# A change to a kernel

A Trainium2 kernel in raw Bass. Each change is traced through the code before it is run; then its result is given, and at the end why.

## The inputs

From the reference program:

~~~python
kernel_name = 'mk_macaron_d1_jaxref_r4_d1dc18'
~~~

The reference program's inputs, by name, type and shape:

~~~text
L0_attn_x: float32 [16, 512, 256]
L0_attn_Wq: float32 [256, 256]
L0_attn_bq: float32 [256]
L0_attn_Wk: float32 [256, 256]
L0_attn_bk: float32 [256]
L0_attn_Wv: float32 [256, 256]
L0_attn_bv: float32 [256]
L0_attn_Wo: float32 [256, 256]
L0_attn_bo: float32 [256]
L0_ffn_sim_matrix: float32 [256, 16]
L0_ffn_gates: float32 [16]
L0_ffn_q_proj: float32 [16, 256, 64]
L0_ffn_k_proj: float32 [16, 256, 64]
L0_ffn_v_proj: float32 [16, 256, 64]
L0_ffn_o_proj: float32 [16, 64, 256]
~~~

## The kernel

This version passes the check below. Parts that the changes do not touch are left out, as marked.

~~~python
from contextlib import ExitStack
import concourse.bass as bass
from concourse import mybir
F32 = mybir.dt.float32
ALU = mybir.AluOpType
ACT = mybir.ActivationFunctionType
ds = bass.ds
P = 128
NB, T, D = 16, 512, 256
KC = D // P
TPB = T // P
TILES = NB * TPB
H, HD = 16, D // 16
HG = 4
GROUPS = H // HG
E, ED = 16, 64
QKV = 3 * ED
TOPK = 31
ROUNDS = (TOPK + 7) // 8
LAST = TOPK - 8 * (ROUNDS - 1) - 1
TH = 8 * (ROUNDS - 1) + LAST
PASSES = 2 * ROUNDS - 1
STEEP = 2.0 ** 80
MASKED = -1.0e30
BIG = 3.0e38
CTXW = HG * (HD + 1)
SPAN = 64
UNITS, PAIRS, QUADS = SPAN, SPAN // 2, SPAN // 4
TILE = SPAN // TPB
RING = 16
RINGX = 7
FIRST, LOOP, FINAL = -2, (2, 13), 17
SC, EV, TOP, NBIAS, REL, SUB, EXP, TR, PTE, PV, CT, CTT, CTX = 2, 3, 4, 6, 7, 8, 9, 16, 17, 18, 19, 20, 21
AT = {
    "a": {k: v - 2 * TILE for k, v in {
        "ctx_rec": 69, "ctx_norm": 71, "ctxT": 72, "x": 74, "x_mean": 75, "x_sq": 76, "x_rstd": 77, "h": 78,
        "hT": 79, "h_rinv": 79, "lg": 81, "shift": 82, "top": 83, "pair": 84, "repl": 85, "gate": 87,
        "gate_exp": 88, "gate_em": 89, "gate_sum": 90, "rw": 91, "rwT": 92, "rw_st": 93, "hs": 96, "qkv": 104,
        "qkT": 105, "sc": 107, "sc_max": 107, "sc_nmax": 109, "sc_exp": 110, "sc_rec": 111, "sc_norm": 112,
        "pT": 114, "rb2": 110, "attT": 116, "mix": 117, "y": 119, "out": 120,
    }.items()},
    "b": {k: v - SPAN for k, v in {
        "x_ld": -51, "x_sum": -48, "x_mean": -47, "x_sq": -46, "x_rstd": -45, "h": -44, "hT": -43, "h_rinv": -43,
        "lg": -41, "shift": -40, "top": -39, "pair": -38, "repl": -37, "gate": -34, "gate_exp": -33,
        "gate_em": -32, "gate_sum": -31, "rw": -30, "rwT": -29, "rw_st": -28, "hs": -24, "qkv": -16, "qkT": -15,
        "sc": -14, "sc_max": -13, "sc_nmax": -11, "sc_exp": -10, "sc_rec": -9, "sc_norm": -8, "pT": -6,
        "rb2": -10, "attT": -4, "mix": -3, "y": 0, "y_mean": 2, "y_sq": 3, "y_rstd": 4, "y_norm": 5, "xn": 8,
    }.items()},
}
PROJ = {"Q0": 57 - SPAN, "K0": 59 - SPAN, "V0": 61 - SPAN, "V1": 62 - SPAN, "Q1": 68 - SPAN, "K1": 70 - SPAN}
VMOVE = 7
FILLS = {
    "a": {k: (AT["a"][k], TILE, TILES) for k in ("ctxT", "x", "hT", "lg", "rwT", "qkT", "sc", "pT", "attT", "y")},
    "b": {k: (AT["b"][k], TILE, TILES) for k in ("hT", "lg", "rwT", "qkT", "sc", "pT", "attT", "y", "xn")}
    | {k: (s, SPAN, NB) for k, s in PROJ.items()},
}
CHUNKS = {(n, c): (AT[n]["hs"] + 2 * c, TILE, TILES) for n in "ab" for c in range(4)}
GROUPED = {n: (AT[n]["qkv"], TILE, TILES) for n in "ab"}
MIXES = {n: (AT[n]["mix"], TILE, TILES) for n in "ab"}
class Window:
    def __init__(self, v, lo, hi):
        self.v, self.lo, self.hi = v, lo, hi
    def count(self, k, c):
        return self.v * k + c if k else c
def due(w, j, slot, period, total):
    if (j - slot) % period:
        return None
    k, c = SPAN // period, (j - slot) // period
    lo, hi = k * w.lo + c, k * w.hi + c
    if hi < 0 or lo >= total:
        return None
    assert 0 <= lo and hi < total
    return w.count(k, c), c
def earlier(w, j, events):
    k_all = c_all = 0
    for slot, period, total in events:
        k, c = SPAN // period, -((slot - j) // period)
        lo, hi = k * w.lo + c, k * w.hi + c
        if hi <= 0:
            continue
        if lo >= total:
            c_all += total
        elif w.lo == w.hi:
            c_all += min(max(lo, 0), total)
        else:
            assert 0 <= lo and hi <= total
            k_all, c_all = k_all + k, c_all + c
    return w.count(k_all, c_all)
def fill(n, w, j):
    return earlier(w, j, FILLS[n].values())
def build(nc, x, wqk, bqk, wv, bv, wo, bo, sim, gates, wf, wof, out):
    with ExitStack() as ctx:
        def sb(name, *shape):
            return ctx.enter_context(nc.sbuf_tensor(name, list(shape), F32))
        def bank(name):
            return ctx.enter_context(nc.psum_tensor(name, [P, 512], F32))
        def sem(name):
            return ctx.enter_context(nc.semaphore(name))
# ... lines 99 to 103 left out
        keep = sb("keep", P, 2)
# ... lines 105 to 114 left out
        wqk_sb = sb("wqk_sb", P, 2 * KC, D)
        wv_sb = sb("wv_sb", P, KC, D)
        bias = sb("bias", P, 2, 2, 2)
        kbias = sb("kbias", P, 2)
        bv_col = sb("bv_col", P, KC)
        bo_row = sb("bo_row", 1, 2, D)
        xnT = sb("xnT", P, KC, T)
        QT = sb("QT", P, 2, 2, T)
        KT = sb("KT", P, 2, T)
        V = sb("V", P, TPB, H, 2 * HD)
        Vst = sb("Vst", P, TPB, D)
        S = sb("S", P, RING, T)
        W = sb("W", P, 2, T)
        M8 = sb("M8", P, RING, 8 * ROUNDS)
        NBI = sb("NBI", P, RING, 2)
        RL = sb("RL", P, 2, T)
# ... lines 131 to 135 left out
        ctxT = sb("ctxT", P, KC, P)
        x1r = sb("x1r", P, RINGX * D)
        RB = sb("RB", P, 2, 4, P)
        HS = sb("HS", P, 2, 4, KC, P)
# ... lines 140 to 142 left out
        xn = sb("xn", P, D)
        smy, mny, vsy, vey, rstdy, nmry = (sb(n, P, 1) for n in ("smy", "mny", "vsy", "vey", "rstdy", "nmry"))
        class Job:
            def __init__(self, n):
# ... lines 147 to 156 left out
                (self.sm, self.mn, self.vs, self.ve, self.rstd, self.nmr, self.ss, self.sg, self.rinv, self.na,
                 self.nv, self.gs, self.rgs, self.mxr, self.nm, self.rs, self.rrs) = (
                    sb(f"{k}_{n}", P, 1) for k in ("sm", "mn", "vs", "ve", "rstd", "nmr", "ss", "sg", "rinv", "na",
                                                   "nv", "gs", "rgs", "mxr", "nm", "rs", "rrs"))
                self.rwT = sb(f"rwT_{n}", E, P)
                self.qk = sb(f"qk_{n}", P, 2 * ED)
                self.v = sb(f"v_{n}", P, TPB, 2, ED)
                self.qT = sb(f"qT_{n}", ED, P)
                self.kT = sb(f"kT_{n}", ED, T)
                self.Sr = sb(f"Sr_{n}", P, T)
                self.PTf = sb(f"PTf_{n}", P, T)
                self.attT = sb(f"attT_{n}", P, P)
                self.rows = nc.dram_tensor(f"rows_{n}", (2, E, P), F32, kind="Internal").ap()
                self.F = bank(f"pF{n}")
                self.sem = {k: sem(f"{k}_{n}") for k in (
                    "full", "read", "x_in", "x_sum", "x_mean", "x_sq", "x_eps", "x_rstd", "x_bias", "h_norm", "h_sq",
                    "h_guard", "h_rinv", "shift", "top", "pair", "repl", "gate", "gate_exp", "gate_em", "gate_sum",
                    "gate_rec", "rw", "rw_st", "sc_max", "sc_nmax", "sc_exp", "sc_rec", "sc_norm")}
        jobs = {n: Job(n) for n in "ab"}
        jobs["a"].sem.update({k: sem(k) for k in ("ctx_rec", "ctx_norm", "out_st")})
        jobs["b"].sem.update({k: sem(k) for k in ("y_mean", "y_sq", "y_eps", "y_rstd", "y_bias", "xn_norm")})
        pST = [bank(f"pST{i}") for i in range(HG)]
        pO = bank("pO")
        pQ = bank("pQ")
        s_ld_sim, s_ld_wof, s_ld_att, s_ld_wo = (sem(n) for n in ("s_ld_sim", "s_ld_wof", "s_ld_att", "s_ld_wo"))
        s_ld_x = [sem(f"s_ld_x{t}") for t in range(TPB)]
        s_ld_wf = [sem(f"s_ld_wf{k}") for k in range(4)]
        LD_ATT = 5 * GROUPS + 4
# ... lines 185 to 194 left out
        s_hs, s_qk, s_qr, s_rb2, s_mix, s_yd = (sem(n) for n in ("s_hs", "s_qk", "s_qr", "s_rb2", "s_mix", "s_yd"))
        block = ctx.enter_context(nc.Block())
        def wait(eng, s, v):
            if not isinstance(v, int) or v > 0:
                eng.wait_ge(s, v)
        def held(eng, s, v):
            wait(eng, s, v)
            eng.sem_inc(s_passed[eng.engine], 1)
        def emit(eng, slot):
            for i in range(FIRST, LOOP[0]):
                for j in range(SPAN):
                    slot(Window(i, i, i), j)
            with eng.Fori(LOOP[0], LOOP[1] + 1) as i:
                for j in range(SPAN):
                    slot(Window(i, *LOOP), j)
            for i in range(LOOP[1] + 1, FINAL + 1):
                for j in range(SPAN):
                    slot(Window(i, i, i), j)
        def tile(J, key, w, j, ahead=0):
            return due(w, j + ahead, J.at[key], TILE, TILES) if key in J.at else None
        def chunk_no(w, j):
            return earlier(w, j, CHUNKS.values())
        def at_proj(key, w, j):
            return due(w, j, PROJ[key], SPAN, NB)
        x_t = x.rearrange("b (n p) d -> (b n) p d", p=P)
        out_t = out.rearrange("b (n p) d -> (b n) p d", p=P)
        @block.sync
        def _(sp):
# ... lines 223 to 231 left out
            for c in range(2):
                sp.dma_start(bias[:, c, 0, :], bqk[2 * c]).then_inc(s_ld_att, 16)
                sp.dma_start(bias[HD:P, c, 1, :], bqk[2 * c + 1, 0:P - HD, :]).then_inc(s_ld_att, 16)
            def late_loads():
                sp.dma_start(wof_sb[:], wof).then_inc(s_ld_wof, 16)
                for g in range(GROUPS):
                    c, odd = g // 2, g % 2
                    dst = wqk_sb[:].rearrange("p a (c h o d) -> p a c h o d", c=2, h=HG, o=2)
                    for a in range(2 * KC):
                        sp.dma_start(dst[:, a, c, :, odd, :],
                                     wqk[g, :, a, :].rearrange("p (h e) -> p h e", h=HG)[:, :, 0:HD]
                                     ).then_inc(s_ld_att, 16)
                    sp.dma_start(wv_sb[:, :, g * HG * HD:(g + 1) * HG * HD], wv[g]).then_inc(s_ld_att, 16)
                sp.dma_start(wo_sb[:], wo).then_inc(s_ld_wo, 16)
                sp.dma_start(bo_row[:, 0, :], bo).then_inc(s_ld_wo, 16)
                for k in range(KC):
                    sp.dma_start(bv_col[:, k:k + 1], bv[2 * k:2 * k + 2].rearrange("g m a -> (g m) a")
                                 ).then_inc(s_ld_wo, 16)
            def ffn(J, w, j):
                q = J.sem
                if at := tile(J, "x_ld", w, j):
                    t, c = at
                    if not (isinstance(t, int) and t < TPB):
                        held(sp, q["read"], fill("b", w, j + J.at["y"] - J.at["x_ld"] - SPAN) + 1)
                        held(sp, q["x_in"], 16 * t - 16 * TPB)
                        sp.dma_start(J.x[:, c % TPB, :], x_t[ds(t, 1)].rearrange("a p d -> (a p) d")).then_inc(q["x_in"], 16)
                if at := tile(J, "rw_st", w, j):
                    t, c = at
                    held(sp, q["read"], fill(J.n, w, j + J.at["rwT"] - J.at["rw_st"]) + 1)
                    if not (isinstance(t, int) and t < 2):
                        held(sp, s_mix, earlier(w, j + J.at["mix"] - J.at["rw_st"] - 2 * TILE, MIXES.values()) + 1)
                    sp.dma_start(J.rows[c % 2], J.rwT[:]).then_inc(q["rw_st"], 16)
                for k in range(4):
                    if at := tile(J, "hs", w, j, 3 - 2 * k):
                        t, c = at
                        held(sp, q["rw_st"], 16 * t + 16)
                        held(sp, s_hs, chunk_no(w, j + 3) - 1)
                        sp.dma_start(RB[:, k % 2, :, :].rearrange("p e t -> p (e t)"),
                                     J.rows[c % 2, 4 * k:4 * k + 4, :].rearrange("e t -> (e t)").partition_broadcast(P)
                                     ).then_inc(s_rb[k % 2], 16)
                        if k == 1 and isinstance(t, int) and (J.n, t) == ("b", 0):
                            late_loads()
                if at := tile(J, "rb2", w, j):
                    t, c = at
                    held(sp, q["rw_st"], 16 * t + 16)
                    held(sp, s_mix, earlier(w, j, MIXES.values()))
                    pairs = J.rows[c % 2].rearrange("(c o) t -> o c t", o=2)
                    for o in range(2):
                        sp.dma_start(RB2[o * ED:(o + 1) * ED, :, :], pairs[o].partition_broadcast(ED)
                                     ).then_inc(s_rb2, 16)
                if at := tile(J, "out", w, j):
                    t, c = at
                    held(sp, q["read"], fill("a", w, j + J.at["y"] - J.at["out"]) + 1)
                    sp.dma_start(out_t[ds(t, 1)].rearrange("a p d -> (a p) d"), y[:]).then_inc(q["out_st"], 16)
            def slot(w, j):
                for n in "ab":
                    ffn(jobs[n], w, j)
            emit(sp, slot)
            sp.wait_ge(jobs["a"].sem["out_st"], 16 * TILES)
        @block.tensor
        def _(pe):
            pe.wait_ge(s_cst, 3)
            pe.wait_ge(s_simsq, 1)
            for c in range(KC):
                mm = nc.tensor.matmul(pQ[:, 0:E], ones[:], simsq[:, c, :], start=c == 0, stop=c == KC - 1)
            mm.then_inc(s_simps, 1)
            pe.wait_ge(s_grec, 1)
            nc.tensor.matmul(pO[:, 0:E], ones[0:1, :], gate_row[:, 3, :], start=True, stop=True).then_inc(s_gps, 1)
            pe.wait_ge(s_simn, 1)
            pe.wait_ge(s_sig, 1)
            def turn_bias():
                pe.wait_ge(s_ld_wo, 64)
                for c in range(KC):
                    nc.tensor.matmul(pO[0:1, 0:D], bv_col[:, c:c + 1], wo_sb[:, c, :], start=c == 0, stop=False)
                nc.tensor.matmul(pO[0:1, 0:D], ones[0:1, 0:1], bo_row[:, 0, :], start=False, stop=True).then_inc(s_bop, 1)
            def ffn(J, w, j):
                q, F = J.sem, J.F
                n = fill(J.n, w, j)
                if at := tile(J, "ctxT", w, j):
                    t, c = at
                    wait(pe, q["read"], n)
                    pe.wait_ge(q["ctx_norm"], t + 1)
                    cn = ctxn[:].rearrange("p g h d -> p (g h d)")
                    for k in range(KC):
                        mm = nc.tensor.transpose(F[:, k * P:(k + 1) * P], cn[:, k * P:(k + 1) * P], ident[:])
                    mm.then_inc(q["full"], 1)
                if at := tile(J, "x", w, j):
                    t, c = at
                    wait(pe, q["read"], n)
                    pe.wait_ge(jobs["b"].sem["y_sq"], t + 1)
                    pe.wait_ge(s_bo, 1)
                    for k in range(KC):
                        nc.tensor.matmul(F[:, 0:D], ctxT[:, k, :], wo_sb[:, k, :], start=k == 0, stop=False)
                    nc.tensor.matmul(F[:, 0:D], ones[0:1, :], bo_row[:, 1, :], start=False, stop=False)
                    nc.tensor.matmul(F[:, 0:D], ident[:], x1r[:, ds((t % RINGX) * D, D)], start=False, stop=True
                                     ).then_inc(q["full"], 1)
                if at := tile(J, "hT", w, j):
                    t, c = at
                    wait(pe, q["read"], n)
                    pe.wait_ge(q["h_norm"], t + 1)
                    for k in range(KC):
                        mm = nc.tensor.transpose(F[:, k * P:(k + 1) * P], J.h[:, k * P:(k + 1) * P], ident[:])
                    mm.then_inc(q["full"], 1)
                if at := tile(J, "lg", w, j):
# ... lines 336 to 341 left out
                if at := tile(J, "rwT", w, j):
                    t, c = at
                    wait(pe, q["read"], n)
                    pe.wait_ge(q["rw"], t + 1)
                    nc.tensor.transpose(F[0:E, 0:P], J.rw[:], ident[:]).then_inc(q["full"], 1)
                if at := tile(J, "qkT", w, j):
                    t, c = at
                    wait(pe, q["read"], n)
                    held(pe, s_qr, earlier(w, j, GROUPED.values()))
                    for k in range(2):
                        mm = nc.tensor.transpose(F[0:ED, k * P:(k + 1) * P], J.qk[:, k * ED:(k + 1) * ED], ident[:])
                    mm.then_inc(q["full"], 1)
                if at := tile(J, "sc", w, j):
                    t, c = at
                    m = c % TPB
                    wait(pe, q["read"], n)
                    nc.tensor.matmul(F[:, 0:(m + 1) * P], J.qT[:], J.kT[:, 0:(m + 1) * P], start=True, stop=False)
                    nc.tensor.matmul(F[:, m * P:(m + 1) * P], ident[:], tri[:], start=False, stop=True
                                     ).then_inc(q["full"], 1)
                if at := tile(J, "pT", w, j):
                    t, c = at
                    wait(pe, q["read"], n)
                    pe.wait_ge(q["sc_norm"], t + 1)
                    for k in range(c % TPB + 1):
                        mm = nc.tensor.transpose(F[:, k * P:(k + 1) * P], J.Sr[:, k * P:(k + 1) * P], ident[:])
                    mm.then_inc(q["full"], 1)
                if at := tile(J, "attT", w, j):
                    t, c = at
                    wait(pe, q["read"], n)
                    for k in range(c % TPB + 1):
                        mm = nc.tensor.matmul(F[:, 0:P], J.v[:, k, :, :].rearrange("p o d -> p (o d)"),
                                              J.PTf[:, k * P:(k + 1) * P], start=k == 0, stop=k == c % TPB)
                    mm.then_inc(q["full"], 1)
                if at := tile(J, "y", w, j, 1):
                    t, c = at
                    if isinstance(t, int) and (J.n, t) == ("b", 0):
                        pe.wait_ge(s_half, 1)
                    wait(pe, q["read"], fill(J.n, w, j + 1))
                    pe.wait_ge(s_mix, earlier(w, j + 1, MIXES.values()))
                    for k in range(4):
                        nc.tensor.matmul(F[:, 0:D], mixT[:, k, :], wof_sb[:, k, :], start=k == 0, stop=False)
                if at := tile(J, "y", w, j):
                    t, c = at
                    for k in range(4, 8):
                        mm = nc.tensor.matmul(F[:, 0:D], mixT[:, k, :], wof_sb[:, k, :], start=False, stop=False)
                    mm.then_inc(s_yd, 1)
                    nc.tensor.matmul(F[:, 0:D], ident[:], J.x[:, c % TPB, :], start=False, stop=True
                                     ).then_inc(q["full"], 1)
                if at := tile(J, "xn", w, j):
                    t, c = at
                    wait(pe, q["read"], n)
                    pe.wait_ge(q["xn_norm"], t + 1)
                    for k in range(KC):
                        mm = nc.tensor.transpose(F[:, k * P:(k + 1) * P], xn[:, k * P:(k + 1) * P], ident[:])
                    mm.then_inc(q["full"], 1)
            def project(w, j):
                q, F = jobs["b"].sem, jobs["b"].F
                for c in range(2):
                    for i, key in enumerate((f"Q{c}", f"K{c}")):
                        if not at_proj(key, w, j):
                            continue
                        wait(pe, q["read"], fill("b", w, j))
                        for k in range(KC):
                            mm = nc.tensor.matmul(F[:], wqk_sb[:, i * KC + k, c * P:(c + 1) * P], xnT[:, k, :],
                                                  start=k == 0, stop=k == KC - 1)
                        mm.then_inc(q["full"], 1)
                    if at_proj(f"V{c}", w, j):
                        wait(pe, q["read"], fill("b", w, j))
                        for m in range(2):
                            for k in range(KC):
                                mm = nc.tensor.matmul(F[:, m * D:(m + 1) * D],
                                                      xnT[:, k, (2 * c + m) * P:(2 * c + m + 1) * P], wv_sb[:, k, :],
                                                      start=k == 0, stop=k == KC - 1)
                        mm.then_inc(q["full"], 1)
            def scores(n, c):
                m, g = c % QUADS // GROUPS, c % GROUPS
                for h in range(HG):
                    r = 32 * h
                    nc.tensor.matmul(pST[h][:], QT[r:r + 32, g // 2, g % 2, m * P:(m + 1) * P], KT[r:r + 32, g // 2, :],
                                     start=True, stop=True).then_inc(s_sc, 1)
            def group(J, w, j):
                for k in range(4):
                    if at := tile(J, "hs", w, j, -1 - 2 * k):
                        t, c = at
                        if k == 0:
                            wait(pe, s_qr, earlier(w, j, GROUPED.values()))
                        if isinstance(t, int) and (J.n, t) == ("b", 0):
                            pe.wait_ge(s_ld_wf[k], 16)
                        pe.wait_ge(s_hs, chunk_no(w, j))
                        for e in range(4):
                            for i in range(KC):
                                at = (4 * k + e) * QKV
                                mm = nc.tensor.matmul(pQ[:, 0:QKV], HS[:, k % 2, e, i, :], wf_sb[:, i, at:at + QKV],
                                                      start=k + e + i == 0, stop=(k, e, i) == (3, 3, 1))
                        mm.then_inc(s_qk, 1)
            def slot(w, j):
                for n in "ab":
                    ffn(jobs[n], w, j)
                if (w.lo, j) == (-1, 0):
                    turn_bias()
                    pe.wait_ge(s_ld_att, 16 * LD_ATT)
                project(w, j)
                if at := due(w, j, TR, 4, QUADS * NB):
                    n, c = at
                    pe.wait_ge(s_ev, w.count(SPAN, 4 * (c + 4)) if w.lo != w.hi else min(4 * (n + 4), UNITS * NB))
                    for h in range(HG):
                        pe.wait_ge(s_ex, w.count(SPAN, 4 * c + h + 1))
                        for k in range(TPB):
                            mm = nc.tensor.transpose(pST[h][:, k * P:(k + 1) * P],
                                                     S[:, (4 * c + h) % RING, k * P:(k + 1) * P], ident[:])
                        mm.then_inc(s_pt, 1)
                if at := due(w, j, CTT, 4, QUADS * NB):
                    n, c = at
                    pe.wait_ge(s_oc, n + 1)
                    nc.tensor.transpose(pO[:, P:2 * P], cT[:], ident[:]).then_inc(s_ot, 1)
                if at := due(w, j, SC, 4, QUADS * NB):
                    n, c = at
                    if c % QUADS in (0, 2):
                        key = "K0" if c % QUADS == 0 else "K1"
                        sl = PROJ[key] - SC - (c % QUADS) * 4 + j
                        pe.wait_ge(jobs["b"].sem["read"], fill("b", w, sl) + 1)
                    wait(pe, s_pe, w.count(SPAN, 4 * (c - 3)))
                    scores(n, c)
                if at := due(w, j, PV, 4, QUADS * NB):
                    n, c = at
                    g = c % GROUPS
                    if c % QUADS < GROUPS:
                        pe.wait_ge(s_vm, w.count(GROUPS, c // QUADS * GROUPS + g + 1))
                    wait(pe, s_o, n)
                    pe.wait_ge(s_pe, w.count(SPAN, 4 * (c + 1)))
                    for k in range(TPB):
                        for h in range(HG):
                            mm = nc.tensor.matmul(pO[32 * h:32 * h + 32, 0:P], V[:, k, HG * g + h, :],
                                                  PTs[:, h, k * P:(k + 1) * P], start=k == 0, stop=k == TPB - 1)
                    mm.then_inc(s_pv, 1)
                for n in "ab":
                    group(jobs[n], w, j)
            emit(pe, slot)
        @block.scalar
        def _(act):
            act.wait_ge(s_ld_sim, 32)
            nc.scalar.activation(gate_row[:, 1, :], gate_row[:, 0, :], ACT.Exp, scale=-1.0).then_inc(s_gexp, 1)
            act.wait_ge(s_gps, 1)
            nc.scalar.copy(sig[:], pO[:, 0:E]).then_inc(s_sig, 1)
            def ffn(J, w, j):
                q, F = J.sem, J.F
                if J.n == "b" and (at := tile(J, "x_sum", w, j)):
# ... lines 489 to 491 left out
                    else:
                        act.wait_ge(q["x_in"], 16 * t - 16 * TPB + 16)
                    nc.scalar.activation(J.junk[:], J.x[:, c % TPB, :], ACT.Copy, accum_out=J.sm[:]).then_inc(q["x_sum"], 1)
                if at := tile(J, "x_sq", w, j):
                    t, c = at
                    act.wait_ge(q["x_mean"], t + 1)
                    nc.scalar.activation(J.junk[:], J.x[:, c % TPB, :], ACT.Square, bias=J.mn[:], accum_out=J.vs[:]
                                         ).then_inc(q["x_sq"], 1)
                if at := tile(J, "h", w, j):
                    t, c = at
# ... lines 502 to 506 left out
                if at := tile(J, "gate_exp", w, j):
                    t, c = at
                    act.wait_ge(q["gate"], 7 * t + 7)
                    nc.scalar.activation(J.eg[:], J.RL[:], ACT.Exp, bias=J.nv[:]).then_inc(q["gate_exp"], 1)
                if at := tile(J, "gate_sum", w, j):
                    t, c = at
                    act.wait_ge(q["gate_em"], t + 1)
                    nc.scalar.activation(J.eg[:], J.em[:], ACT.Copy, accum_out=J.gs[:]).then_inc(q["gate_sum"], 1)
                if at := tile(J, "sc_exp", w, j):
                    t, c = at
# ... lines 517 to 520 left out
                if at := tile(J, "sc_norm", w, j):
# ... lines 522 to 525 left out
                if at := tile(J, "qkv", w, j):
# ... lines 527 to 531 left out
                if at := tile(J, "y_sq", w, j):
# ... lines 533 to 536 left out
                if at := tile(J, "y_norm", w, j):
# ... lines 538 to 541 left out
            def leave(J, w, j):
# ... lines 543 to 545 left out
                if tile(J, "ctxT", w, j):
# ... lines 547 to 552 left out
                if at := tile(J, "hT", w, j):
                    t, c = at
                    if not (isinstance(t, int) and t < 2):
                        act.wait_ge(s_hs, chunk_no(w, j + J.at["hs"] + 6 - J.at["hT"] - 2 * TILE) + 1)
                    act.wait_ge(q["full"], n)
                    nc.scalar.copy(J.hT[:, c % 2, :], F[:, 0:D]).then_inc(q["read"], 1)
                if at := tile(J, "lg", w, j):
                    t, c = at
                    act.wait_ge(q["h_rinv"], t + 1)
                    act.wait_ge(q["full"], n)
                    nc.scalar.activation(J.Lr[:], F[:, 0:E], ACT.Copy, scale=J.rinv[:]).then_inc(q["read"], 1)
                if at := tile(J, "rwT", w, j):
                    t, c = at
                    wait(act, q["rw_st"], 16 * t)
                    act.wait_ge(q["full"], n)
                    nc.scalar.copy(J.rwT[:], F[0:E, 0:P]).then_inc(q["read"], 1)
                if at := tile(J, "qkT", w, j):
                    t, c = at
                    m = c % TPB
                    act.wait_ge(q["full"], n)
                    nc.scalar.copy(J.qT[:], F[0:ED, 0:P])
                    nc.scalar.copy(J.kT[:, m * P:(m + 1) * P], F[0:ED, P:2 * P]).then_inc(q["read"], 1)
                if at := tile(J, "sc", w, j):
                    t, c = at
                    wide = (c % TPB + 1) * P
                    act.wait_ge(q["full"], n)
                    nc.scalar.copy(J.Sr[:, 0:wide], F[:, 0:wide]).then_inc(q["read"], 1)
                if at := tile(J, "pT", w, j):
                    t, c = at
                    wide = (c % TPB + 1) * P
                    act.wait_ge(q["full"], n)
                    nc.scalar.copy(J.PTf[:, 0:wide], F[:, 0:wide]).then_inc(q["read"], 1)
                if at := tile(J, "attT", w, j):
                    t, c = at
                    wait(act, s_mix, earlier(w, j, MIXES.values()))
                    act.wait_ge(q["full"], n)
                    nc.scalar.copy(J.attT[:], F[:, 0:P]).then_inc(q["read"], 1)
                if at := tile(J, "y", w, j):
                    t, c = at
                    if J.n == "a":
                        wait(act, q["out_st"], 16 * t)
                        act.wait_ge(q["full"], n)
                        nc.scalar.copy(y[:], F[:, 0:D]).then_inc(q["read"], 1)
                    else:
                        held(act, q["full"], n)
                        nc.scalar.activation(x1r[:, ds((t % RINGX) * D, D)], F[:, 0:D], ACT.Copy, accum_out=smy[:]
                                             ).then_inc(q["read"], 1)
                if at := tile(J, "xn", w, j):
                    t, c = at
                    m = c % TPB
                    act.wait_ge(q["full"], n)
                    nc.scalar.copy(xnT[:, :, m * P:(m + 1) * P], two).then_inc(q["read"], 1)
            def leave_projection(w, j):
                q, F = jobs["b"].sem, jobs["b"].F
                n = fill("b", w, j) + 1
                for c in range(2):
                    if at_proj(f"Q{c}", w, j):
                        act.wait_ge(q["full"], n)
                        nc.scalar.activation(QT[:, c, 0, :], F[:], ACT.Identity, scale=keep[:, 0:1], bias=bias[:, c, 0, 0:1])
                        nc.scalar.activation(QT[:, c, 1, :], F[:], ACT.Identity, scale=keep[:, 1:2], bias=bias[:, c, 1, 0:1]
                                             ).then_inc(q["read"], 1)
                    if at_proj(f"K{c}", w, j):
                        act.wait_ge(q["full"], n)
                        nc.scalar.activation(KT[:, c, :], F[:], ACT.Identity, bias=kbias[:, c:c + 1]).then_inc(q["read"], 1)
                    if at_proj(f"V{c}", w, j):
                        act.wait_ge(q["full"], n)
                        nc.scalar.copy(Vst[:, 2 * c:2 * c + 2, :], F[:].rearrange("p (n m) -> p n m", n=2)
                                       ).then_inc(q["read"], 1)
            def slot(w, j):
                if (w.lo, j) == divmod(AT["b"]["hs"], SPAN):
                    act.wait_ge(s_ld_wof, 16)
                    nc.scalar.mul(wof_sb[:], wof_sb[:], 0.5).then_inc(s_half, 1)
                if (w.lo, j) == (-1, 0):
                    act.wait_ge(s_bop, 1)
                    nc.scalar.copy(bo_row[:, 1, :], pO[0:1, 0:D]).then_inc(s_bo, 1)
                    act.wait_ge(s_kb, 1)
                if at := due(w, j, EV, 4, QUADS * NB):
                    n, c = at
                    wait(act, s_pt, w.count(SPAN, 4 * (c - 3)))
                    for h in range(HG):
                        act.wait_ge(s_sc, w.count(SPAN, 4 * c + h + 1))
                        nc.scalar.copy(S[:, (4 * c + h) % RING, :], pST[h][:]).then_inc(s_ev, 1)
                if at := due(w, j, PTE, 4, QUADS * NB):
                    n, c = at
                    wait(act, s_pv, n)
                    for h in range(HG):
                        act.wait_ge(s_pt, w.count(SPAN, 4 * c + h + 1))
                        nc.scalar.copy(PTs[:, h, :], pST[h][:]).then_inc(s_pe, 1)
                if at := due(w, j, REL, 1, UNITS * NB):
                    u, c = at
                    act.wait_ge(s_nb, w.count(PAIRS, c // 2 + 1))
                    wait(act, s_sub, w.count(SPAN, c - 1))
                    nc.scalar.activation(RL[:, c % 2, :], S[:, c % RING, :], ACT.Relu, bias=NBI[:, c % RING, 1:2],
                                         scale=-STEEP).then_inc(s_rl, 1)
                if at := due(w, j, EXP, 1, UNITS * NB):
                    u, c = at
                    act.wait_ge(s_sub, u + 1)
                    nc.scalar.activation(S[:, c % RING, :], S[:, c % RING, :], ACT.Exp, bias=NBI[:, c % RING, 0:1],
                                         scale=HD ** -0.5).then_inc(s_ex, 1)
                if at := due(w, j, CT, 4, QUADS * NB):
                    n, c = at
                    act.wait_ge(s_pv, n + 1)
                    nc.scalar.copy(cT[:], pO[:, 0:P]).then_inc(s_oc, 1)
                if at := due(w, j, CTX, 4, QUADS * NB):
                    n, c = at
                    g, m = c % GROUPS, c // GROUPS % 2
                    if g == 0 and not (isinstance(n, int) and n < 2 * GROUPS):
                        act.wait_ge(jobs["a"].sem["ctx_norm"], w.count(TPB, c // GROUPS - 1))
                    act.wait_ge(s_ot, n + 1)
                    nc.scalar.copy(ctxr[:, m, g, :].rearrange("p (h e) -> p h e", h=HG),
                                   pO[:, P:2 * P].rearrange("p (h e) -> p h e", h=HG)[:, :, 0:HD + 1]).then_inc(s_o, 1)
                for g in range(GROUPS):
                    if due(w, j, VMOVE + 4 * g, SPAN, NB):
                        nc.scalar.copy(V[:, :, HG * g:HG * (g + 1), 0:HD],
                                       Vst[:, :, g * HG * HD:(g + 1) * HG * HD].rearrange("p n (h d) -> p n h d", h=HG)
                                       ).then_inc(s_vm, 1)
                for n in "ab":
                    ffn(jobs[n], w, j)
                for n in "ab":
                    leave(jobs[n], w, j)
                leave_projection(w, j)
            emit(act, slot)
        @block.vector
        def _(dve):
            nc.vector.memset(bias[:], 0.0).then_inc(s_ini, 1)
            dve.wait_ge(s_ld_sim, 32)
            nc.vector.tensor_tensor(simsq[:], simn[:], simn[:], ALU.mult).then_inc(s_simsq, 1)
# ... lines 680 to 700 left out
            def ffn(J, w, j):
                q = J.sem
                if at := tile(J, "ctx_rec", w, j):
                    t, c = at
                    held(dve, s_o, GROUPS * t + GROUPS)
                    nc.vector.reciprocal(crec[:], ctxr[:, c % 2, :, :].rearrange("p g (h e) -> p g h e", h=HG)[:, :, :, HD]
                                         ).then_inc(q["ctx_rec"], 1)
                if at := tile(J, "top", w, j):
                    t, c = at
                    held(dve, q["shift"], t + 1)
                    nc.vector.max(J.v8[:], J.L[:]).then_inc(q["top"], 1)
                if at := tile(J, "repl", w, j):
                    t, c = at
                    held(dve, q["pair"], t + 1)
                    nc.vector.match_replace(J.R[:], J.mr8[:], J.L[:], -BIG).then_inc(q["repl"], 1)
                if at := tile(J, "sc_max", w, j):
                    t, c = at
# ... lines 718 to 720 left out
            def slot(w, j):
                if (w.lo, j) == (-1, 0):
                    dve.wait_ge(s_ld_att, 16 * LD_ATT)
                    nc.vector.tensor_tensor(kbias[:], bias[:, :, 0, 1], bias[:, :, 1, 1], ALU.add).then_inc(s_kb, 1)
                if at := due(w, j, TOP, 2, PAIRS * NB):
                    n, c = at
                    src = [S[:, (2 * c + i) % RING, :] for i in range(2)]
                    for k in range(PASSES):
                        for i in range(2):
                            m = M8[:, (2 * c + i) % RING, k // 2 * 8:k // 2 * 8 + 8]
                            if k == 0:
                                held(dve, s_ev, w.count(SPAN, 2 * c + i + 1))
                            else:
                                held(dve, s_tk, w.count(PAIRS * 2 * PASSES, c * 2 * PASSES + 2 * k + i - 1))
                            if k % 2 == 0:
                                nc.vector.max(m, src[i]).then_inc(s_tk, 1)
                            else:
                                nc.vector.match_replace(W[:, i, :], m, src[i], -BIG).then_inc(s_tk, 1)
                                src[i] = W[:, i, :]
                for n in "ab":
                    ffn(jobs[n], w, j)
# ... lines 742 to 758 left out
            def power(src, v1, v2, op1, op2, guarded, out, exponent, guard_ready, out_ready, t):
                ops = (op1,) if op2 is None else (op1, op2)
                nc.gpsimd.tensor_scalar(guarded[:], src[:], v1, v2, *ops).then_inc(guard_ready, 1)
                pool.wait_ge(guard_ready, t + 1)
                nc.gpsimd.tensor_tensor(out[:], guarded[:], exponent[:, 0:1], ALU.pow).then_inc(out_ready, 1)
            def ffn(J, w, j):
                q = J.sem
                if at := tile(J, "ctx_norm", w, j):
# ... lines 767 to 772 left out
                if at := tile(J, "x_mean", w, j):
# ... lines 774 to 778 left out
                    nc.gpsimd.tensor_scalar(J.mn[:], J.sm[:], -1.0 / D, None, ALU.mult).then_inc(q["x_mean"], 1)
                if at := tile(J, "x_rstd", w, j):
# ... lines 781 to 785 left out
                if at := tile(J, "h_rinv", w, j):
# ... lines 787 to 789 left out
                if at := tile(J, "shift", w, j):
                    t, c = at
                    pool.wait_ge(q["read"], fill(J.n, w, j + J.at["lg"] - J.at["shift"]) + 1)
                    nc.gpsimd.tensor_tensor(J.L[:], J.Lr[:], sig[:], ALU.subtract).then_inc(q["shift"], 1)
                if at := tile(J, "pair", w, j):
                    t, c = at
                    held(pool, q["top"], t + 1)
                    nc.gpsimd.tensor_copy(J.mr8[:, 0:2], J.v8[:, 0:2]).then_inc(q["pair"], 1)
                if at := tile(J, "gate", w, j):
# ... lines 799 to 810 left out
                if at := tile(J, "gate_em", w, j):
                    t, c = at
                    pool.wait_ge(q["gate_exp"], t + 1)
                    nc.gpsimd.tensor_tensor(J.em[:], J.eg[:], J.mk[:], ALU.mult).then_inc(q["gate_em"], 1)
                if at := tile(J, "rw", w, j):
# ... lines 816 to 819 left out
                    nc.gpsimd.tensor_scalar(J.rw[:], J.em[:], J.rgs[:], None, ALU.mult).then_inc(q["rw"], 1)
                for k in range(4):
                    if at := tile(J, "hs", w, j, -2 * k):
# ... lines 823 to 831 left out
                if at := tile(J, "sc_nmax", w, j):
                    t, c = at
                    held(pool, q["sc_max"], t + 1)
                    nc.gpsimd.tensor_scalar(J.nm[:], J.mxr[:], -ED ** -0.5, None, ALU.mult).then_inc(q["sc_nmax"], 1)
                if at := tile(J, "sc_rec", w, j):
                    t, c = at
                    pool.wait_ge(q["sc_exp"], t + 1)
                    nc.gpsimd.tensor_tensor(J.rrs[:], J.rs[:], minus_one[:, 0:1], ALU.pow).then_inc(q["sc_rec"], 1)
                if at := tile(J, "mix", w, j):
# ... lines 841 to 847 left out
                if at := tile(J, "y_mean", w, j):
                    t, c = at
                    held(pool, q["read"], fill("b", w, j + J.at["y"] - J.at["y_mean"]) + 1)
                    nc.gpsimd.tensor_scalar(mny[:], smy[:], -1.0 / D, None, ALU.mult).then_inc(q["y_mean"], 1)
                if at := tile(J, "y_rstd", w, j):
# ... lines 853 to 857 left out
            def slot(w, j):
                if at := due(w, j, NBIAS, 2, PAIRS * NB):
                    n, c = at
                    e = 2 * c % RING
                    pool.wait_ge(s_tk, w.count(PAIRS * 2 * PASSES, (c + 1) * 2 * PASSES))
                    nc.gpsimd.tensor_tensor(NBI[:, e:e + 2, :], M8[:, e:e + 2, 0:TH + 1:TH], edge[:], ALU.mult
                                            ).then_inc(s_nb, 1)
                if at := due(w, j, SUB, 1, UNITS * NB):
                    u, c = at
                    pool.wait_ge(s_rl, u + 1)
                    nc.gpsimd.tensor_tensor(S[:, c % RING, :], S[:, c % RING, :], RL[:, c % 2, :], ALU.subtract
                                            ).then_inc(s_sub, 1)
                for n in "ab":
                    ffn(jobs[n], w, j)
            emit(pool, slot)
def kernel(**inputs):
# ... lines 874 to 877 left out
    def heads(w):
        w = w.reshape(GROUPS, HG, HD, -1)
        w = np.concatenate([w, np.zeros_like(w)], axis=2)
        return w.reshape(GROUPS, P, -1)
    def by_chunk(w):
        return w.reshape(-1, P, w.shape[-1]).transpose(1, 0, 2)
# ... lines 884 to 900 left out
    args = [nc.dram_tensor(f"in_{k}", a.shape, mybir.dt.from_np(a.dtype), kind="ExternalInput").ap()
            for k, a in arrays.items()]
    out = nc.dram_tensor("out_y", (NB, T, D), F32, kind="ExternalOutput").ap()
# ... lines 904 to 907 left out
~~~

## The check

Each version is built for the chip and then run in the instruction-level simulator with its race detector on. The run must end, and the outputs must be finite and agree with the reference within bounds. A version can fail by a data race, a semaphore race, a deadlock, NaN or inf, wrong values, a read of memory that it has not written, or a refusal by the build. The simulator fills memory that was never written with NaN and refuses most reads of bytes that still belong to an earlier tile.

## Change 1, to the kernel above

~~~diff
--- before.py
+++ after.py
@@ -47,12 +47,14 @@
         "rb2": -10, "attT": -4, "mix": -3, "y": 0, "y_mean": 2, "y_sq": 3, "y_rstd": 4, "y_norm": 5, "xn": 8,
     }.items()},
 }
+PBANK = {"Q0": "b", "K0": "a", "V0": "b", "V1": "a", "Q1": "b", "K1": "a"}
 PROJ = {"Q0": 57 - SPAN, "K0": 59 - SPAN, "V0": 61 - SPAN, "V1": 62 - SPAN, "Q1": 68 - SPAN, "K1": 70 - SPAN}
 VMOVE = 7
 FILLS = {
-    "a": {k: (AT["a"][k], TILE, TILES) for k in ("ctxT", "x", "hT", "lg", "rwT", "qkT", "sc", "pT", "attT", "y")},
+    "a": {k: (AT["a"][k], TILE, TILES) for k in ("ctxT", "x", "hT", "lg", "rwT", "qkT", "sc", "pT", "attT", "y")}
+    | {k: (s, SPAN, NB) for k, s in PROJ.items() if PBANK[k] == "a"},
     "b": {k: (AT["b"][k], TILE, TILES) for k in ("hT", "lg", "rwT", "qkT", "sc", "pT", "attT", "y", "xn")}
-    | {k: (s, SPAN, NB) for k, s in PROJ.items()},
+    | {k: (s, SPAN, NB) for k, s in PROJ.items() if PBANK[k] == "b"},
 }
 CHUNKS = {(n, c): (AT[n]["hs"] + 2 * c, TILE, TILES) for n in "ab" for c in range(4)}
 GROUPED = {n: (AT[n]["qkv"], TILE, TILES) for n in "ab"}
@@ -166,7 +168,7 @@
                 self.Sr = sb(f"Sr_{n}", P, T)
                 self.PTf = sb(f"PTf_{n}", P, T)
                 self.attT = sb(f"attT_{n}", P, P)
-                self.rows = nc.dram_tensor(f"rows_{n}", (2, E, P), F32, kind="Internal").ap()
+                self.rows = nc.dram_tensor(f"rows_{n}", (TPB, E, P), F32, kind="Internal").ap()
                 self.F = bank(f"pF{n}")
                 self.sem = {k: sem(f"{k}_{n}") for k in (
                     "full", "read", "x_in", "x_sum", "x_mean", "x_sq", "x_eps", "x_rstd", "x_bias", "h_norm", "h_sq",
@@ -258,16 +260,16 @@
                 if at := tile(J, "rw_st", w, j):
                     t, c = at
                     held(sp, q["read"], fill(J.n, w, j + J.at["rwT"] - J.at["rw_st"]) + 1)
-                    if not (isinstance(t, int) and t < 2):
-                        held(sp, s_mix, earlier(w, j + J.at["mix"] - J.at["rw_st"] - 2 * TILE, MIXES.values()) + 1)
-                    sp.dma_start(J.rows[c % 2], J.rwT[:]).then_inc(q["rw_st"], 16)
+                    if not (isinstance(t, int) and t < TPB):
+                        held(sp, s_mix, earlier(w, j + J.at["mix"] - J.at["rw_st"] - SPAN, MIXES.values()) + 1)
+                    sp.dma_start(J.rows[c % TPB], J.rwT[:]).then_inc(q["rw_st"], 16)
                 for k in range(4):
                     if at := tile(J, "hs", w, j, 3 - 2 * k):
                         t, c = at
                         held(sp, q["rw_st"], 16 * t + 16)
                         held(sp, s_hs, chunk_no(w, j + 3) - 1)
                         sp.dma_start(RB[:, k % 2, :, :].rearrange("p e t -> p (e t)"),
-                                     J.rows[c % 2, 4 * k:4 * k + 4, :].rearrange("e t -> (e t)").partition_broadcast(P)
+                                     J.rows[c % TPB, 4 * k:4 * k + 4, :].rearrange("e t -> (e t)").partition_broadcast(P)
                                      ).then_inc(s_rb[k % 2], 16)
                         if k == 1 and isinstance(t, int) and (J.n, t) == ("b", 0):
                             late_loads()
@@ -275,7 +277,7 @@
                     t, c = at
                     held(sp, q["rw_st"], 16 * t + 16)
                     held(sp, s_mix, earlier(w, j, MIXES.values()))
-                    pairs = J.rows[c % 2].rearrange("(c o) t -> o c t", o=2)
+                    pairs = J.rows[c % TPB].rearrange("(c o) t -> o c t", o=2)
                     for o in range(2):
                         sp.dma_start(RB2[o * ED:(o + 1) * ED, :, :], pairs[o].partition_broadcast(ED)
                                      ).then_inc(s_rb2, 16)
@@ -395,24 +397,25 @@
                         mm = nc.tensor.transpose(F[:, k * P:(k + 1) * P], xn[:, k * P:(k + 1) * P], ident[:])
                     mm.then_inc(q["full"], 1)
             def project(w, j):
-                q, F = jobs["b"].sem, jobs["b"].F
                 for c in range(2):
                     for i, key in enumerate((f"Q{c}", f"K{c}")):
                         if not at_proj(key, w, j):
                             continue
-                        wait(pe, q["read"], fill("b", w, j))
+                        J = jobs[PBANK[key]]
+                        wait(pe, J.sem["read"], fill(J.n, w, j))
                         for k in range(KC):
-                            mm = nc.tensor.matmul(F[:], wqk_sb[:, i * KC + k, c * P:(c + 1) * P], xnT[:, k, :],
+                            mm = nc.tensor.matmul(J.F[:], wqk_sb[:, i * KC + k, c * P:(c + 1) * P], xnT[:, k, :],
                                                   start=k == 0, stop=k == KC - 1)
-                        mm.then_inc(q["full"], 1)
+                        mm.then_inc(J.sem["full"], 1)
                     if at_proj(f"V{c}", w, j):
-                        wait(pe, q["read"], fill("b", w, j))
+                        J = jobs[PBANK[f"V{c}"]]
+                        wait(pe, J.sem["read"], fill(J.n, w, j))
                         for m in range(2):
                             for k in range(KC):
-                                mm = nc.tensor.matmul(F[:, m * D:(m + 1) * D],
+                                mm = nc.tensor.matmul(J.F[:, m * D:(m + 1) * D],
                                                       xnT[:, k, (2 * c + m) * P:(2 * c + m + 1) * P], wv_sb[:, k, :],
                                                       start=k == 0, stop=k == KC - 1)
-                        mm.then_inc(q["full"], 1)
+                        mm.then_inc(J.sem["full"], 1)
             def scores(n, c):
                 m, g = c % QUADS // GROUPS, c % GROUPS
                 for h in range(HG):
@@ -457,9 +460,10 @@
                 if at := due(w, j, SC, 4, QUADS * NB):
                     n, c = at
                     if c % QUADS in (0, 2):
-                        key = "K0" if c % QUADS == 0 else "K1"
-                        sl = PROJ[key] - SC - (c % QUADS) * 4 + j
-                        pe.wait_ge(jobs["b"].sem["read"], fill("b", w, sl) + 1)
+                        for key in ("Q0", "K0") if c % QUADS == 0 else ("Q1", "K1"):
+                            J = jobs[PBANK[key]]
+                            sl = PROJ[key] - SC - (c % QUADS) * 4 + j
+                            pe.wait_ge(J.sem["read"], fill(J.n, w, sl) + 1)
                     wait(pe, s_pe, w.count(SPAN, 4 * (c - 3)))
                     scores(n, c)
                 if at := due(w, j, PV, 4, QUADS * NB):
@@ -603,21 +607,23 @@
                     act.wait_ge(q["full"], n)
                     nc.scalar.copy(xnT[:, :, m * P:(m + 1) * P], two).then_inc(q["read"], 1)
             def leave_projection(w, j):
-                q, F = jobs["b"].sem, jobs["b"].F
-                n = fill("b", w, j) + 1
                 for c in range(2):
                     if at_proj(f"Q{c}", w, j):
-                        act.wait_ge(q["full"], n)
-                        nc.scalar.activation(QT[:, c, 0, :], F[:], ACT.Identity, scale=keep[:, 0:1], bias=bias[:, c, 0, 0:1])
-                        nc.scalar.activation(QT[:, c, 1, :], F[:], ACT.Identity, scale=keep[:, 1:2], bias=bias[:, c, 1, 0:1]
-                                             ).then_inc(q["read"], 1)
+                        J = jobs[PBANK[f"Q{c}"]]
+                        act.wait_ge(J.sem["full"], fill(J.n, w, j) + 1)
+                        nc.scalar.activation(QT[:, c, 0, :], J.F[:], ACT.Identity, scale=keep[:, 0:1], bias=bias[:, c, 0, 0:1])
+                        nc.scalar.activation(QT[:, c, 1, :], J.F[:], ACT.Identity, scale=keep[:, 1:2], bias=bias[:, c, 1, 0:1]
+                                             ).then_inc(J.sem["read"], 1)
                     if at_proj(f"K{c}", w, j):
-                        act.wait_ge(q["full"], n)
-                        nc.scalar.activation(KT[:, c, :], F[:], ACT.Identity, bias=kbias[:, c:c + 1]).then_inc(q["read"], 1)
+                        J = jobs[PBANK[f"K{c}"]]
+                        act.wait_ge(J.sem["full"], fill(J.n, w, j) + 1)
+                        nc.scalar.activation(KT[:, c, :], J.F[:], ACT.Identity, bias=kbias[:, c:c + 1]
+                                             ).then_inc(J.sem["read"], 1)
                     if at_proj(f"V{c}", w, j):
-                        act.wait_ge(q["full"], n)
-                        nc.scalar.copy(Vst[:, 2 * c:2 * c + 2, :], F[:].rearrange("p (n m) -> p n m", n=2)
-                                       ).then_inc(q["read"], 1)
+                        J = jobs[PBANK[f"V{c}"]]
+                        act.wait_ge(J.sem["full"], fill(J.n, w, j) + 1)
+                        nc.scalar.copy(Vst[:, 2 * c:2 * c + 2, :], J.F[:].rearrange("p (n m) -> p n m", n=2)
+                                       ).then_inc(J.sem["read"], 1)
             def slot(w, j):
                 if (w.lo, j) == divmod(AT["b"]["hs"], SPAN):
                     act.wait_ge(s_ld_wof, 16)
~~~

### Trace

1. Hunks in order.
 - `PBANK` is new; `FILLS` moves K0, V1 and K1 from bank b's count to bank a's.
 - `J.rows` in DRAM grows from 2 to `TPB` = 4 slots.
 - `rw_st`: the wait on `s_mix` goes back `SPAN` instead of `2 * TILE`; the index becomes `c % TPB`.
 - `hs` and `rb2` loads: index `c % TPB`.
 - `project`: bank, `full` and `read` are chosen by `PBANK`.
 - `SC`: two waits (Q and K) replace the one on K.
 - `leave_projection`: bank and semaphores by `PBANK`, with the count from `fill(J.n, w, j) + 1`.

2. Rows ring. `t = 4w + c`, so `c % 4` equals `t % 4`, and store, `hs` loads and `rb2` loads all use it. Slot reuse is by tile t-4. The store waits on `earlier(w, j + mix - rw_st - SPAN) + 1`, which is the mix count through the mix of tile t-4 of the same job. For a, `rw_st` is slot 61 and `mix` 85, so j - 40 is passed. In the loop, MIXES "a" gives c >= ceil(-125/16) = -7, so lo >= 1; for b, c <= 6 and hi <= 58 of 64. The asserts in `earlier` hold. Mix of t-4 uses that tile's loads, and the guard `t < TPB` skips only first uses. DRAM cost is small. Nothing wrong appears here.

3. `xnT` ordering. K0 now waits on a's `read` and no longer on b's. Does it still see `xnT`? Q0 (slot 57, bank b) waits b's `read` for all fills before 57, which includes the last `xn` at 56, and PE meets that wait before K0. V1 follows V0 and K1 follows Q1 in the same way. For overwriting `xnT`, ACT's `xn` copy waits on b's `full` from a transpose that PE issues after K1; the Trainium skill's TensorE page says matmuls start and complete in program order. This closes.

4. Slots of bank a. Subtracting 32 from the table and taking mod 16: ctxT 40→8, x 42→10, hT 47→15, lg 49→1, rwT 60→12, qkT 73→9, sc 75→11, pT 82→2, attT 84→4, y 87→7. The projections added are K0 = -5 (j = 59, mod 16 = 11), V1 = -2 (j = 62, mod 16 = 14), K1 = 6 (mod 16 = 6). Slot 14 is free. Slot 11 belongs to sc. Slot 6 is where `tile(J, "y", w, j, 1)` opens the y accumulation.

5. For comparison, bank b uses 5, 7, 3, 1, 2, 10, 12, 0, 8, with y opened at 15; the old projections at 9, 11, 13, 14, 4, 6 hit none of these. The old placement was free of collisions, and the b part left there remains so.

6. K0 against sc. Is there any window where both are due at j = 59? For sc: (59 - 75)/16 = -1, so t = 4w - 1. For K0: (59 + 5)/64 = 1, so the batch is w + 1. At w = -1 and w = 0 sc has t < 0 and nothing happens. At w = 1, t = 3 and K0 is batch 2: both are due.

7. What orders them? `earlier` counts `-((slot - j) // period)`, that is, events strictly before j. So both get the same n = `fill("a", 1, 59)`. PE in slot 59: sc waits `read >= n`, writes `F[:, 0:512]` (m = 3), increments `full`. Then `project` waits `J.sem["read"]` for the same n, already met, and K0 writes all of `J.F[:]` with start=True. No line between waits for ACT's read of sc. Job b has no fill at mod 11 either.

8. ACT in slot 59: `leave` for sc waits on a's `full` and does `nc.scalar.copy(J.Sr[:, 0:wide], F[:, 0:wide])`, wide = 512. How its n is set is left out, but a wait that admits sc's fill cannot hold back PE. `leave_projection` then waits `full >= fill("a", w, 59) + 1`, the value that sc alone already reaches; so the KT activation is not ordered after K0's matmul either. PE writing and ScalarE reading one bank with no order is the bank collision of the Trainium skill's PSUM page; queue order on PE says nothing about ACT having read. Two unordered pairs follow: K0 write against the sc copy, and K0 write against the KT read. The `SC` wait of `fill + 1` is likewise met by sc's read instead of K0's.

9. K1 against y. At j = 6: y ahead gives (7 - 87)/16 = -5, so t = 4w - 5; K1 is batch w. First joint window: w = 2 (t = 3), the first loop trip. PE's y opening waits `wait(pe, q["read"], fill(J.n, w, j + 1))`. `fill("a", w, 7)` includes K1 at slot 6, whose matmuls come afterwards in `project` on the same PE queue. ACT reads K1 only after its `full`. PE thus waits for a read that needs its own later instruction: a hang, certain if w = 2, j = 6 is reached.

10. V1 at 62 on bank a: the preceding fill is rwT at 60, the next hT at 63, each with counted waits. This one closes. The `SC` waits use `sl` = -7 and -5 (for j = 2) and 4 and 6 (for j = 10); the counts stay in range.

11. Ranking. The unordered bank access at w = 1, j = 59 is in the unrolled part, before the loop. It is due on every schedule, since no semaphore stands between the two. The hang at w = 2, j = 6 is certain too but comes 11 slots later. With the race detector on, the race on bank `pFa` should be reported first; the hang is the second candidate, should the deadlock be reported instead.

Verdict before the run: it fails with a data race (chance of passing: 2 in 100).

### Result

The version failed with a data race.

~~~text
PsumBankConflict: PSUM bank conflict (core 0): Activation READ(pFa) and the earlier PE WRITE(pFa) both use PSUM bank 0, partitions 0-31, and nothing orders them: the earlier instruction is PE instruction #2041 and engine Activation is only synchronized with PE instructions through #2040.
Prior Instruction I-4402 :  PE Matmult wait:S[read_a]>=48 out=[dt.float32@pFa_set:[[512, 128], [1, 512]]] in=[dt.float32@xnT_set:[[1024, 128], [1, 512]], dt.float32@wqk_sb_set+512:[[1024, 128], [1, 128]]] start_tensor_calc=True stop_tensor_calc=False tile_size=(128, 128) tile_position=(0, 0) 
Current Instruction I-11381 : ACT TensorCopy wait:S[full_a]>=49 out=[dt.float32@Sr_a_set:[[512, 128], [1, 512]]] in=[dt.float32@pFa_set:[[512, 128], [1, 512]]]  update:S[read_a]++1
~~~

## Trying a fix

Steps 6 to 8 of the trace found this: the PE write that waits for `read_a` at 48 is K0, and the ACT copy into `Sr_a` at `full_a` 49 is sc. Step 9 gives the same slip for K1 against y's opening. Both need free residues modulo 16 on bank a: 13 and 5.

~~~diff
--- before.py
+++ after.py
@@ -49,5 +49,5 @@
 }
 PBANK = {"Q0": "b", "K0": "a", "V0": "b", "V1": "a", "Q1": "b", "K1": "a"}
-PROJ = {"Q0": 57 - SPAN, "K0": 59 - SPAN, "V0": 61 - SPAN, "V1": 62 - SPAN, "Q1": 68 - SPAN, "K1": 70 - SPAN}
+PROJ = {"Q0": 57 - SPAN, "K0": 61 - SPAN, "V0": 61 - SPAN, "V1": 62 - SPAN, "Q1": 68 - SPAN, "K1": 69 - SPAN}
 VMOVE = 7
 FILLS = {
~~~

K0 at 61 follows rwT at 60 and precedes V1 at 62; K1 at 5 follows attT at 4 and is read before y opens at 6. Every fill of bank a then has its own counted turn. K0 shares slot 61 only with V0, on bank b. Both stay clear of the `xn` copies and of the scores that use their half of `KT`. The tighter run of waits and the left-out lines are the remaining risk, and a small one. Chance of passing: 88 in 100.

The patched version passed the check.

The run confirms that the patched version builds and passes, so neither the bank race nor the hang of step 9 remains in the simulator; it was not run on a chip. The patch cures the fault: K0 and K1 get slots of their own in bank a, and no wait is added. `PBANK`, the rows ring and both `SC` waits stay. It gives up two slots of lead for K0. Moving K1 was not tested alone.

## Why change 1 failed

The rule comes from the code: fills of one bank need distinct slots. `earlier` counts only events strictly before `j`, so two fills due at the same `j` get the same number and the second does not wait for the first one's reader. Before the change the projections were all on bank b, where their residues met none of the tile fills.

The hang has a rule of its own: no fill may fall between the opening of an accumulation and its close, because the opening's wait, taken at `j + 1`, would count that fill's read before PE has issued it.

A chip would be harmed: the Trainium skill's PSUM page has a TensorE write against a ScalarE read in one bank and quadrant raise `PSUM_COLLISION` and return wrong data, and K0 can destroy scores not yet copied.

The trace in hindsight. Steps 6 to 8 decided it: the shared slot, the equal `n`, and ACT's unordered read.

Step 8 left sc's `n` in ACT open because its line is left out; the message settles it, one above the count that K0 waits for. The second pair in step 8, the KT read, was not reported separately.

The hang of step 9 was never reached in a run, but it recounts correctly. In the patched version y still opens at residue 6 and fills at 7, while K1 is at 5, so the opening's wait counts a read whose matmuls PE has already issued.

To carry over. When fills move to another PSUM bank whose handshake counts events strictly before a slot, reduce the slots of that bank modulo the tile period and check that no fill coincides with a tile fill; two projections need only differ modulo `SPAN`. Check also that PE issues no other fill of that bank between the opening of a fill opened one slot early and its close.
